# A change to a kernel

A Trainium2 kernel in Tile for eight cores. Each change is traced through the code before it is run; then its result is given, and at the end why.

## The kernel

This version passes the check below.

~~~python
import ml_dtypes
import numpy as np
import concourse.tile as tile
from concourse import mybir
BF = mybir.dt.bfloat16
F32 = mybir.dt.float32
ALU = mybir.AluOpType
ACTF = mybir.ActivationFunctionType
AX = mybir.AxisListType
ET = mybir.EngineType
NT = 8
UT = 2
NU = NT // UT
UW = UT * 128
NB = 2 * UT
E = 8
H = 16
NORM = 8 ** -0.5
EPS = 1e-5
def input_shard_spec():
    c8 = ("core_a", "core_b", "hbm")
    return {"x": (c8, None, None), "ctx_1024": (c8, None, None)}
def kernel(tc, ins, outs):
    nc = tc.nc
    x, ctx = ins["x"], ins["ctx_1024"]
    out = outs[0]
    ws = [ins["L0_xattn_Wq"], ins["L0_xattn_Wk"], ins["L0_xattn_Wv"]]
    rw, up_w, down_w = ins["L0_ffn_router_w"], ins["L0_ffn_up_w"], ins["L0_ffn_down_w"]
    eye = np.eye(128, dtype=np.float32)
    mk = np.zeros((128, 4, 64), np.float32)
    for p in range(128):
        mk[p, (p // 8) % 4, :] = 1.0
    cst = np.concatenate([eye, mk.reshape(128, 256)], axis=1)
    cst_d = nc.inline_tensor(cst.astype(ml_dtypes.bfloat16), name="cst")
    with (
        tc.sbuf_pool(name="per", bufs=1) as per,
        tc.sbuf_pool(name="wk", bufs=4) as wk,
        tc.psum_pool(name="pbig", bufs=2) as pbig,
        tc.psum_pool(name="psm", bufs=4) as psm,
    ):
        xs = [per.tile([128, UT, 128], BF, name=f"xs{u}") for u in range(NU)]
        cs = [per.tile([128, UT, 128], BF, name=f"cs{u}") for u in range(NU)]
        wsb = per.tile([128, 3, 128], BF, name="wsb")
        rwb = per.tile([128, E], BF, name="rwb")
        upb = [per.tile([128, 512], BF, name=f"up{e}") for e in range(E)]
        dnb = [per.tile([128, 4, 128], BF, name=f"down{e}") for e in range(E)]
        cb = per.tile([128, 384], BF, name="cb")
        xv = x.rearrange("b n d -> (b n) d").rearrange("(u t p) d -> u p t d", t=UT, p=128)
        cv = ctx.rearrange("b n d -> (b n) d").rearrange("(u p t) d -> u p t d", t=UT, p=128)
        zer = per.tile([128, 512], BF, name="zer")
        nc.vector.memset(zer[:], 0.0)
        for u in range(1, NU):
            nc.gpsimd.dma_start(out=xs[u][:], in_=xv[u])
        nc.scalar.dma_start(out=cs[0][:], in_=cv[0])
        nc.sync.dma_start(out=xs[0][:], in_=xv[0])
        nc.scalar.dma_start(out=wsb[:, 1, :], in_=ws[1][:, :])
        nc.sync.dma_start(out=cb[:], in_=cst_d[:, :])
        nc.sync.dma_start(out=wsb[:, 0, :], in_=ws[0][:, :])
        nc.sync.dma_start(out=cs[1][:], in_=cv[1])
        nc.sync.dma_start(out=wsb[:, 2, :], in_=ws[2][:, :])
        for u in range(2, NU):
            nc.sync.dma_start(out=cs[u][:], in_=cv[u])
        nc.sync.dma_start(out=rwb[:], in_=rw[:, :])
        for e in range(E):
            nc.sync.dma_start(out=upb[e][:], in_=up_w[e])
            nc.sync.dma_start(out=dnb[e][:], in_=down_w[e].rearrange("(p c) d -> p c d", c=4))
        ident = cb[:, 0:128]
        maskj = cb[:, 128:384].rearrange("p (j k) -> p j k", j=4)
        nc.scalar.preload_act_table_set("natural_log_exp_and_others")
        epst = per.tile([128, UT], F32, name="epst")
        nc.gpsimd.memset(epst[:], EPS)
        ebase = per.tile([128, UT, E], F32, name="ebase")
        nc.gpsimd.memset(ebase[:], float(np.e))
        mhalf = per.tile([128, UT], F32, name="mhalf")
        nc.gpsimd.memset(mhalf[:], -0.5)
        vx = [per.tile([128, NB, 8, 9], BF, name=f"vx{u}") for u in range(NU)]
        for u in range(NU):
            nc.gpsimd.memset(vx[u][:, :, :, 8:9], 1.0)
        wT = per.tile([128, 3, 128], BF, name="wT")
        h2 = [per.tile([128, UT, 128], F32, name=f"h2_{u}") for u in range(NU)]
        x2T = [per.tile([128, UW], BF, name=f"x2T{u}") for u in range(NU)]
        wg = [per.tile([128, UT, E], F32, name=f"wg{u}") for u in range(NU)]
        ys = [per.tile([128, UT, 128], BF, name=f"ys{u}") for u in range(NU)]
        def warm(n, w=512):
            pw = psm.tile([128, 512], F32, name="warm", tag="s")
            for _ in range(n):
                nc.tensor.matmul(pw[:, 0:w], lhsT=zer[:, 0:128], rhs=zer[:, 0:w], start=True, stop=True)
        def weights_t(i, eng):
            pw = psm.tile([128, 128], BF, name="pw", tag="s")
            nc.tensor.transpose(out=pw[:], in_=wsb[:, i, :], identity=ident)
            if eng is nc.scalar:
                nc.scalar.copy(wT[:, i, :], pw[:])
            else:
                eng.tensor_copy(wT[:, i, :], pw[:])
        def layernorm(src, dst, tag, fast):
            st = wk.tile([128, UT, 6], F32, name="st", tag=f"st{tag}")
            mv = wk.tile([128, UT, 2], F32, name="mv", tag=f"mv{tag}")
            for i in range(UT):
                nc.vector.bn_stats(out=st[:, i, :], in_=src[:, i, :])
            for i in range(UT):
                nc.vector.bn_aggr(out=mv[:, i, :], in_=st[:, i, :])
            rs = wk.tile([128, UT], F32, name="rs", tag=f"rs{tag}")
            if fast:
                nc.scalar.activation(rs[:], mv[:, :, 1], ACTF.Ln, bias=epst[:, 0:1])
                nc.scalar.activation(rs[:], rs[:], ACTF.Exp, scale=-0.5)
            else:
                nc.gpsimd.tensor_tensor(out=rs[:], in0=mv[:, :, 1], in1=epst[:], op=ALU.add)
                nc.gpsimd.tensor_tensor(out=rs[:], in0=rs[:], in1=mhalf[:], op=ALU.pow)
            def apply(eng):
                for i in range(UT):
                    eng.tensor_scalar(
                        out=dst[:, i, :], in0=src[:, i, :], scalar1=mv[:, i, 0:1], scalar2=rs[:, i:i + 1],
                        op0=ALU.subtract, op1=ALU.mult)
            return apply
        def transposed(src, dst, eng):
            pt = psm.tile([128, UW], BF, name="pt", tag="s")
            for i in range(UT):
                nc.tensor.transpose(out=pt[:, i * 128:(i + 1) * 128], in_=src[:, i, :], identity=ident)
            if eng is nc.scalar:
                nc.scalar.copy(dst, pt[:])
            else:
                eng.tensor_copy(dst, pt[:])
        unit = [dict() for _ in range(NU)]
        es = [per.tile([128, 4, NB, 2, 64], BF, name=f"es{u}") for u in range(NU)]
        def ln1(u):
            xn = unit[u]["xn"] = wk.tile([128, UT, 128], BF, name="xn")
            unit[u]["ap"] = layernorm(xs[u], xn, "a", u < 2)
        def ctr(u):
            cT = unit[u]["cT"] = wk.tile([128, UW], BF, name="cT")
            pt = psm.tile([128, UW], BF, name="pt", tag="s")
            for i in range(UT):
                nc.tensor.transpose(out=pt[:, i * 128:(i + 1) * 128], in_=cs[u][:, i, :], identity=ident)
            nc.vector.tensor_copy(
                cT[:].rearrange("p (b t q) -> p b t q", b=NB, t=UT), pt[:].rearrange("p (t b q) -> p b t q", t=UT, b=NB))
        def kproj(u):
            cT = unit[u]["cT"]
            pk = psm.tile([128, UW], F32, name="pk", tag="s")
            nc.tensor.matmul(pk[:], lhsT=wT[:, 1, :], rhs=cT[:], start=True, stop=True)
            kT = wk.tile([128, NB, 64], BF, name="kT")
            nc.vector.tensor_scalar_max(kT[:], pk[:].rearrange("p (b k) -> p b k", k=64), 0.0)
            km = unit[u]["km"] = wk.tile([128, NB, 4, 64], BF, name="km")
            nc.vector.tensor_tensor(
                out=km[:],
                in0=kT[:].unsqueeze(2).to_broadcast([128, NB, 4, 64]),
                in1=maskj.unsqueeze(1).to_broadcast([128, NB, 4, 64]),
                op=ALU.mult)
        def xtr(u, eng):
            xT = unit[u]["xT"] = wk.tile([128, UW], BF, name="xT")
            transposed(unit[u]["xn"], xT[:], eng)
        def qproj(u):
            pq = psm.tile([128, UW], F32, name="pq", tag="s")
            nc.tensor.matmul(pq[:], lhsT=wT[:, 0, :], rhs=unit[u]["xT"][:], start=True, stop=True)
            qT = unit[u]["qT"] = wk.tile([128, UW], BF, name="qT")
            nc.scalar.activation(qT[:], pq[:], ACTF.Relu)
        def vproj(u, eng):
            cT = unit[u]["cT"]
            pv = psm.tile([128, NB, 64], F32, name="pv", tag="s")
            wv = wT[:, 2, :].rearrange("p (r two d) -> p two r d", two=2, d=8)
            for b in range(NB):
                for hf in range(2):
                    nc.tensor.matmul(
                        pv[64 * hf:64 * hf + 64, b, :],
                        lhsT=cT[:, b * 64:(b + 1) * 64], rhs=wv[:, hf],
                        start=True, stop=True, tile_position=(0, 64 * hf))
            pvv = pv[:].rearrange("p b (r d) -> p b r d", d=8)
            if eng is nc.scalar:
                nc.scalar.activation(vx[u][:, :, :, 0:8], pvv, ACTF.Relu)
            else:
                eng.tensor_scalar_max(vx[u][:, :, :, 0:8], pvv, 0.0)
        def scores(u, s):
            km, qT = unit[u]["km"], unit[u]["qT"]
            sts = pbig.tile([128, 2, 512], F32, name="stp", tag="big")
            for b in range(NB):
                for jj in range(2):
                    for gg in range(2):
                        g = 2 * s + gg
                        c0 = (b * 2 + jj) * 64
                        nc.tensor.matmul(
                            sts[:, gg, c0:c0 + 64],
                            lhsT=km[32 * g:32 * g + 32, b, 2 * jj:2 * jj + 2, :],
                            rhs=qT[32 * g:32 * g + 32, b * 64:(b + 1) * 64],
                            start=True, stop=True, tile_position=(32 * g, 0))
            nc.scalar.activation(
                es[u][:, 2 * s:2 * s + 2].rearrange("p g b j q -> p g (b j q)"), sts[:], ACTF.Exp, scale=NORM)
        def rest(u):
            avs = [psm.tile([128, UT, 8, 9], F32, name="av", tag="s") for _ in range(2)]
            for i in range(UT):
                for pr in range(8):
                    for bp in range(2):
                        b = 2 * i + bp
                        for hf in range(2):
                            nc.tensor.matmul(
                                avs[hf][64 * bp:64 * bp + 64, i, pr],
                                lhsT=es[u][64 * hf:64 * hf + 64, pr // 2, b, pr % 2, :],
                                rhs=vx[u][64 * hf:64 * hf + 64, b, pr],
                                start=True, stop=True, tile_position=(64 * hf, 64 * bp))
            rec = wk.tile([128, 2, UT, 8], F32, name="rec")
            at = wk.tile([128, UT, 8, 2, 8], F32, name="at")
            for hf in range(2):
                nc.vector.reciprocal(rec[:, hf], avs[hf][:, :, :, 8])
            for hf in range(2):
                nc.vector.tensor_tensor(
                    out=at[:, :, :, hf], in0=avs[hf][:, :, :, 0:8],
                    in1=rec[:, hf].unsqueeze(3).to_broadcast([128, UT, 8, 8]), op=ALU.mult)
            nc.vector.tensor_tensor(
                out=h2[u][:], in0=at[:].rearrange("p i r f d -> p i (r f d)"), in1=xs[u][:], op=ALU.add)
            xn2 = wk.tile([128, UT, 128], BF, name="xn2")
            ap = layernorm(h2[u], xn2, "b", u < 2)
            yield
            ap(nc.vector)
            yield
            transposed(xn2, x2T[u][:], nc.vector)
            yield
            pr = psm.tile([128, UT, E], F32, name="pr", tag="s")
            for i in range(UT):
                nc.tensor.matmul(pr[:, i, :], lhsT=x2T[u][:, i * 128:(i + 1) * 128], rhs=rwb[:], start=True, stop=True)
            lg = wk.tile([128, UT, E], F32, name="lg")
            nc.vector.tensor_copy(lg[:], pr[:])
            m8 = wk.tile([128, UT, 8], F32, name="m8")
            for i in range(UT):
                nc.vector.max(out=m8[:, i, :], in_=lg[:, i, :])
            sh = wk.tile([128, UT, E], F32, name="sh")
            nc.vector.tensor_tensor(out=sh[:], in0=lg[:], in1=m8[:, :, 0:1].to_broadcast([128, UT, E]), op=ALU.subtract)
            ex = wk.tile([128, UT, E], F32, name="ex")
            nc.gpsimd.tensor_tensor(out=ex[:], in0=ebase[:], in1=sh[:], op=ALU.pow)
            yield
            sm = wk.tile([128, UT], F32, name="sm")
            eg = wk.tile([128, UT, E], F32, name="eg")
            for i in range(UT):
                nc.vector.scalar_tensor_tensor(
                    out=eg[:, i, :], in0=lg[:, i, :], scalar=m8[:, i, 3:4], in1=ex[:, i, :],
                    op0=ALU.is_ge, op1=ALU.mult, accum_out=sm[:, i:i + 1])
            nc.vector.reciprocal(sm[:], sm[:])
            nc.vector.tensor_tensor(out=wg[u][:], in0=eg[:], in1=sm[:].unsqueeze(2).to_broadcast([128, UT, E]), op=ALU.mult)
            yield
        hts = {}
        def up(u, e):
            upp = pbig.tile([128, 4, UW], F32, name="upp", tag="big")
            uc = upb[e][:].rearrange("p (h c) -> p c h", c=4)
            for c in range(4):
                nc.tensor.matmul(upp[:, c, :], lhsT=uc[:, c, :], rhs=x2T[u][:], start=True, stop=True)
            hT = hts[u, e] = wk.tile([128, 4, UW], BF, name="hT")
            nc.scalar.activation(hT[:], upp[:], ACTF.Gelu_apprx_tanh)
        def down(u, e):
            ph = hts.pop((u, e))
            dn = psm.tile([128, UT, 128], F32, name="dn", tag="s")
            for i in range(UT):
                for c in range(4):
                    nc.tensor.matmul(
                        dn[:, i, :], lhsT=ph[:, c, i * 128:(i + 1) * 128], rhs=dnb[e][:, c, :],
                        start=c == 0, stop=c == 3)
            for i in range(UT):
                dst = ys[u] if e == E - 1 else h2[u]
                nc.vector.scalar_tensor_tensor(
                    out=dst[:, i, :], in0=dn[:, i, :], scalar=wg[u][:, i, e:e + 1], in1=h2[u][:, i, :],
                    op0=ALU.mult, op1=ALU.add)
        with tc.manual_schedule(engines={ET.PE, ET.Activation, ET.DVE}):
            rs = [rest(u) for u in range(NU)]
            V, S, P = nc.vector, nc.scalar, nc.gpsimd
            warm(4)
            ln1(0)
            weights_t(1, S)
            ctr(0)
            weights_t(0, S)
            unit[0]["ap"](V)
            kproj(0)
            xtr(0, S)
            ln1(1)
            weights_t(2, S)
            qproj(0)
            unit[1]["ap"](V)
            xtr(1, V)
            scores(0, 0)
            ctr(1)
            scores(0, 1)
            kproj(1)
            qproj(1)
            ln1(2)
            unit[2]["ap"](P)
            vproj(0, V)
            scores(1, 0)
            ctr(2)
            kproj(2)
            xtr(2, V)
            ln1(3)
            unit[3]["ap"](P)
            qproj(2)
            scores(1, 1)
            next(rs[0])
            scores(2, 0)
            ctr(3)
            kproj(3)
            vproj(1, V)
            next(rs[0])
            xtr(3, V)
            qproj(3)
            scores(2, 1)
            next(rs[0])
            scores(3, 0)
            next(rs[0])
            next(rs[1])
            vproj(2, V)
            next(rs[1])
            scores(3, 1)
            vproj(3, V)
            place = {0: [1], 1: [0, 1], 5: [1]}
            for v in range(2, NU):
                for d in (2, 4, 5, 6, 10):
                    place.setdefault(8 * (v - 2) + d, []).append(v)
            LAG = 2
            steps = [(u, e) for u in range(NU) for e in range(E)]
            for n in range(len(steps) + LAG):
                if n < len(steps):
                    up(*steps[n])
                if n >= LAG:
                    down(*steps[n - LAG])
                for v in place.get(n, []):
                    next(rs[v])
        every = [per.tile([128, 8, UW], BF, name=f"every{u}") for u in range(NU)]
        ov = out.rearrange("b n d -> (b n) d").rearrange("(r u t p) d -> u p r t d", u=NU, t=UT, p=128)
        with tc.collective(replica_groups=[list(range(8))], shared_outs=[t[:] for t in every], sems=NU) as cc:
            for u in range(NU):
                cc.remote_dma_broadcast_einops(
                    every[u][:], ys[u][:].rearrange("p t d -> p (t d)"), remote_sem=cc.sems[u], repeat="R p f -> S p R f")
            for u in range(NU):
                cc.wait_inc(cc.sems[u], 16, acquire=[every[u][:]])
                ev = every[u][:].rearrange("p r (t d) -> p r t d", t=UT)
                for t in range(UT):
                    nc.sync.dma_start(out=ov[u][:, :, t], in_=ev[:, :, t])
~~~

## The check

Each version is built for the chip and then run in the instruction-level simulator with its race detector on. The run must end, and the outputs must be finite and agree with the reference within bounds. A version can fail by a data race, a semaphore race, a deadlock, NaN or inf, wrong values, a read of memory that it has not written, or a refusal by the build. The simulator fills memory that was never written with NaN and refuses most reads of bytes that still belong to an earlier tile. Tile gives a tile its slot at its first write; tiles of one tag take their slots in the order in which the code first writes them, while other ready work may be reordered; a deadlock over slots is found when the kernel is built.

## Change 1, to the kernel above

~~~diff
--- before.py
+++ after.py
@@ -20,6 +20,84 @@
 def input_shard_spec():
     c8 = ("core_a", "core_b", "hbm")
     return {"x": (c8, None, None), "ctx_1024": (c8, None, None)}
+class Plan:
+    OUT = {"PE": 0.2, "ACT": 0.16, "DVE": 0.13, "POOL": 0.2, "LOAD": 0.0}
+    OWN = {"PE": 0.0, "ACT": 0.1, "DVE": 0.055, "POOL": 0.1, "LOAD": 0.0}
+    def __init__(self, slots):
+        self.ops, self.slots = {}, slots
+    def add(self, name, eng, dur, deps, fn=None, take=(), free=(), after=()):
+        self.ops[name] = dict(eng=eng, dur=dur, deps=list(deps), fn=fn, take=list(take), free=list(free), after=list(after))
+    def order(self, filler=None):
+        ops = self.ops
+        succ = {n: [] for n in ops}
+        for n, o in ops.items():
+            for d in o["deps"] + o["after"]:
+                succ[d].append(n)
+        rank = {}
+        def path(n):
+            if n not in rank:
+                o = ops[n]
+                rank[n] = o["dur"] + max(
+                    [path(m) + (self.OWN if ops[m]["eng"] == o["eng"] else self.OUT)[o["eng"]] for m in succ[n]], default=0.0)
+            return rank[n]
+        for n in ops:
+            path(n)
+        end, free_at, seq = {}, {}, []
+        engine = {}
+        taken = {k: [] for k in self.slots}
+        todo = set(ops)
+        def ready(n):
+            o = ops[n]
+            t = engine.get(o["eng"], 0.0)
+            for d in o["deps"]:
+                if d not in end:
+                    return None
+                t = max(t, end[d] + (self.OWN if ops[d]["eng"] == o["eng"] else self.OUT)[ops[d]["eng"]])
+            for d in o["after"]:
+                if d not in end:
+                    return None
+                t = max(t, end[d])
+            need = {}
+            for kind, _ in o["take"]:
+                need[kind] = need.get(kind, 0) + 1
+            for kind, k in need.items():
+                have = len(taken[kind])
+                for i in range(have, have + k):
+                    if i >= self.slots[kind]:
+                        key = taken[kind][i - self.slots[kind]]
+                        if key not in free_at:
+                            return None
+                        t = max(t, free_at[key])
+            return t
+        while todo:
+            best = None
+            for n in todo:
+                t = ready(n)
+                if t is None:
+                    continue
+                key = (t, -rank[n], n)
+                if best is None or key < best[0]:
+                    best = (key, n)
+            (t, _, _), n = best
+            o = ops[n]
+            alt = None
+            for m in todo:
+                if m != n and ops[m]["eng"] == o["eng"] and rank[m] > rank[n]:
+                    tm = ready(m)
+                    if tm is not None and tm - t < 0.3 * o["dur"] and (alt is None or rank[m] > rank[alt[0]]):
+                        alt = (m, tm)
+            if alt:
+                n, t = alt
+                o = ops[n]
+            todo.discard(n)
+            end[n] = t + o["dur"]
+            engine[o["eng"]] = end[n]
+            for kind, k in o["take"]:
+                taken[kind].append(k)
+            for k in o["free"]:
+                free_at[k] = end[n] + self.OUT[o["eng"]]
+            seq.append((t, len(seq), n))
+        return [(t, n) for t, _, n in sorted(seq)]
 def kernel(tc, ins, outs):
     nc = tc.nc
     x, ctx = ins["x"], ins["ctx_1024"]
@@ -49,17 +127,16 @@
         cv = ctx.rearrange("b n d -> (b n) d").rearrange("(u p t) d -> u p t d", t=UT, p=128)
         zer = per.tile([128, 512], BF, name="zer")
         nc.vector.memset(zer[:], 0.0)
-        for u in range(1, NU):
-            nc.gpsimd.dma_start(out=xs[u][:], in_=xv[u])
         nc.scalar.dma_start(out=cs[0][:], in_=cv[0])
         nc.sync.dma_start(out=xs[0][:], in_=xv[0])
         nc.scalar.dma_start(out=wsb[:, 1, :], in_=ws[1][:, :])
         nc.sync.dma_start(out=cb[:], in_=cst_d[:, :])
         nc.sync.dma_start(out=wsb[:, 0, :], in_=ws[0][:, :])
-        nc.sync.dma_start(out=cs[1][:], in_=cv[1])
-        nc.sync.dma_start(out=wsb[:, 2, :], in_=ws[2][:, :])
-        for u in range(2, NU):
+        for u in range(1, NU):
+            nc.sync.dma_start(out=xs[u][:], in_=xv[u])
             nc.sync.dma_start(out=cs[u][:], in_=cv[u])
+            if u == 1:
+                nc.sync.dma_start(out=wsb[:, 2, :], in_=ws[2][:, :])
         nc.sync.dma_start(out=rwb[:], in_=rw[:, :])
         for e in range(E):
             nc.sync.dma_start(out=upb[e][:], in_=up_w[e])
@@ -85,76 +162,74 @@
             pw = psm.tile([128, 512], F32, name="warm", tag="s")
             for _ in range(n):
                 nc.tensor.matmul(pw[:, 0:w], lhsT=zer[:, 0:128], rhs=zer[:, 0:w], start=True, stop=True)
-        def weights_t(i, eng):
-            pw = psm.tile([128, 128], BF, name="pw", tag="s")
+        T = {}
+        def evac(eng, dst, src):
+            if eng == "ACT":
+                nc.scalar.copy(dst, src)
+            else:
+                nc.vector.tensor_copy(dst, src)
+        def relu(eng, dst, src):
+            if eng == "ACT":
+                nc.scalar.activation(dst, src, ACTF.Relu)
+            else:
+                nc.vector.tensor_scalar_max(dst, src, 0.0)
+        def w_tr(i):
+            pw = T["pw", i] = psm.tile([128, 128], BF, name="pw", tag="s")
             nc.tensor.transpose(out=pw[:], in_=wsb[:, i, :], identity=ident)
-            if eng is nc.scalar:
-                nc.scalar.copy(wT[:, i, :], pw[:])
-            else:
-                eng.tensor_copy(wT[:, i, :], pw[:])
-        def layernorm(src, dst, tag, fast):
+        def ln_stats(u, tag, src):
+            mv = T["mv" + tag, u] = wk.tile([128, UT, 2], F32, name="mv", tag=f"mv{tag}")
             st = wk.tile([128, UT, 6], F32, name="st", tag=f"st{tag}")
-            mv = wk.tile([128, UT, 2], F32, name="mv", tag=f"mv{tag}")
             for i in range(UT):
                 nc.vector.bn_stats(out=st[:, i, :], in_=src[:, i, :])
             for i in range(UT):
                 nc.vector.bn_aggr(out=mv[:, i, :], in_=st[:, i, :])
-            rs = wk.tile([128, UT], F32, name="rs", tag=f"rs{tag}")
-            if fast:
+        def ln_rstd(u, tag, eng):
+            mv = T["mv" + tag, u]
+            rs = T["rs" + tag, u] = wk.tile([128, UT], F32, name="rs", tag=f"rs{tag}")
+            if eng == "ACT":
                 nc.scalar.activation(rs[:], mv[:, :, 1], ACTF.Ln, bias=epst[:, 0:1])
                 nc.scalar.activation(rs[:], rs[:], ACTF.Exp, scale=-0.5)
             else:
                 nc.gpsimd.tensor_tensor(out=rs[:], in0=mv[:, :, 1], in1=epst[:], op=ALU.add)
                 nc.gpsimd.tensor_tensor(out=rs[:], in0=rs[:], in1=mhalf[:], op=ALU.pow)
-            def apply(eng):
-                for i in range(UT):
-                    eng.tensor_scalar(
-                        out=dst[:, i, :], in0=src[:, i, :], scalar1=mv[:, i, 0:1], scalar2=rs[:, i:i + 1],
-                        op0=ALU.subtract, op1=ALU.mult)
-            return apply
-        def transposed(src, dst, eng):
-            pt = psm.tile([128, UW], BF, name="pt", tag="s")
+        def ln_apply(u, tag, src, eng):
+            mv, rs = T["mv" + tag, u], T["rs" + tag, u]
+            xn = T["xn" + tag, u] = wk.tile([128, UT, 128], BF, name="xn", tag=f"xn{tag}")
+            for i in range(UT):
+                (nc.vector if eng == "DVE" else nc.gpsimd).tensor_scalar(
+                    out=xn[:, i, :], in0=src[:, i, :], scalar1=mv[:, i, 0:1], scalar2=rs[:, i:i + 1],
+                    op0=ALU.subtract, op1=ALU.mult)
+        def tr(key, src):
+            pt = T[key] = psm.tile([128, UW], BF, name="pt", tag="s")
             for i in range(UT):
                 nc.tensor.transpose(out=pt[:, i * 128:(i + 1) * 128], in_=src[:, i, :], identity=ident)
-            if eng is nc.scalar:
-                nc.scalar.copy(dst, pt[:])
-            else:
-                eng.tensor_copy(dst, pt[:])
-        unit = [dict() for _ in range(NU)]
-        es = [per.tile([128, 4, NB, 2, 64], BF, name=f"es{u}") for u in range(NU)]
-        def ln1(u):
-            xn = unit[u]["xn"] = wk.tile([128, UT, 128], BF, name="xn")
-            unit[u]["ap"] = layernorm(xs[u], xn, "a", u < 2)
-        def ctr(u):
-            cT = unit[u]["cT"] = wk.tile([128, UW], BF, name="cT")
-            pt = psm.tile([128, UW], BF, name="pt", tag="s")
-            for i in range(UT):
-                nc.tensor.transpose(out=pt[:, i * 128:(i + 1) * 128], in_=cs[u][:, i, :], identity=ident)
+        def c_evac(u):
+            cT = T["cT", u] = wk.tile([128, UW], BF, name="cT")
             nc.vector.tensor_copy(
-                cT[:].rearrange("p (b t q) -> p b t q", b=NB, t=UT), pt[:].rearrange("p (t b q) -> p b t q", t=UT, b=NB))
-        def kproj(u):
-            cT = unit[u]["cT"]
-            pk = psm.tile([128, UW], F32, name="pk", tag="s")
-            nc.tensor.matmul(pk[:], lhsT=wT[:, 1, :], rhs=cT[:], start=True, stop=True)
-            kT = wk.tile([128, NB, 64], BF, name="kT")
-            nc.vector.tensor_scalar_max(kT[:], pk[:].rearrange("p (b k) -> p b k", k=64), 0.0)
-            km = unit[u]["km"] = wk.tile([128, NB, 4, 64], BF, name="km")
+                cT[:].rearrange("p (b t q) -> p b t q", b=NB, t=UT),
+                T["pc", u][:].rearrange("p (t b q) -> p b t q", t=UT, b=NB))
+        def x_evac(u, eng):
+            xT = T["xT", u] = wk.tile([128, UW], BF, name="xT")
+            evac(eng, xT[:], T["px", u][:])
+        def proj(key, i, rhs):
+            pk = T[key] = psm.tile([128, UW], F32, name="pk", tag="s")
+            nc.tensor.matmul(pk[:], lhsT=wT[:, i, :], rhs=rhs, start=True, stop=True)
+        def k_relu(u):
+            kT = T["kT", u] = wk.tile([128, NB, 64], BF, name="kT")
+            nc.vector.tensor_scalar_max(kT[:], T["pk", u][:].rearrange("p (b k) -> p b k", k=64), 0.0)
+        def k_mask(u):
+            km = T["km", u] = wk.tile([128, NB, 4, 64], BF, name="km")
             nc.vector.tensor_tensor(
                 out=km[:],
-                in0=kT[:].unsqueeze(2).to_broadcast([128, NB, 4, 64]),
+                in0=T["kT", u][:].unsqueeze(2).to_broadcast([128, NB, 4, 64]),
                 in1=maskj.unsqueeze(1).to_broadcast([128, NB, 4, 64]),
                 op=ALU.mult)
-        def xtr(u, eng):
-            xT = unit[u]["xT"] = wk.tile([128, UW], BF, name="xT")
-            transposed(unit[u]["xn"], xT[:], eng)
-        def qproj(u):
-            pq = psm.tile([128, UW], F32, name="pq", tag="s")
-            nc.tensor.matmul(pq[:], lhsT=wT[:, 0, :], rhs=unit[u]["xT"][:], start=True, stop=True)
-            qT = unit[u]["qT"] = wk.tile([128, UW], BF, name="qT")
-            nc.scalar.activation(qT[:], pq[:], ACTF.Relu)
-        def vproj(u, eng):
-            cT = unit[u]["cT"]
-            pv = psm.tile([128, NB, 64], F32, name="pv", tag="s")
+        def q_relu(u):
+            qT = T["qT", u] = wk.tile([128, UW], BF, name="qT")
+            nc.scalar.activation(qT[:], T["pq", u][:], ACTF.Relu)
+        def v_proj(u):
+            cT = T["cT", u]
+            pv = T["pv", u] = psm.tile([128, NB, 64], F32, name="pv", tag="s")
             wv = wT[:, 2, :].rearrange("p (r two d) -> p two r d", two=2, d=8)
             for b in range(NB):
                 for hf in range(2):
@@ -162,14 +237,11 @@
                         pv[64 * hf:64 * hf + 64, b, :],
                         lhsT=cT[:, b * 64:(b + 1) * 64], rhs=wv[:, hf],
                         start=True, stop=True, tile_position=(0, 64 * hf))
-            pvv = pv[:].rearrange("p b (r d) -> p b r d", d=8)
-            if eng is nc.scalar:
-                nc.scalar.activation(vx[u][:, :, :, 0:8], pvv, ACTF.Relu)
-            else:
-                eng.tensor_scalar_max(vx[u][:, :, :, 0:8], pvv, 0.0)
+        def v_relu(u, eng):
+            relu(eng, vx[u][:, :, :, 0:8], T["pv", u][:].rearrange("p b (r d) -> p b r d", d=8))
         def scores(u, s):
-            km, qT = unit[u]["km"], unit[u]["qT"]
-            sts = pbig.tile([128, 2, 512], F32, name="stp", tag="big")
+            km, qT = T["km", u], T["qT", u]
+            sts = T["st", u, s] = pbig.tile([128, 2, 512], F32, name="stp", tag="big")
             for b in range(NB):
                 for jj in range(2):
                     for gg in range(2):
@@ -180,10 +252,12 @@
                             lhsT=km[32 * g:32 * g + 32, b, 2 * jj:2 * jj + 2, :],
                             rhs=qT[32 * g:32 * g + 32, b * 64:(b + 1) * 64],
                             start=True, stop=True, tile_position=(32 * g, 0))
+        es = [per.tile([128, 4, NB, 2, 64], BF, name=f"es{u}") for u in range(NU)]
+        def expo(u, s):
             nc.scalar.activation(
-                es[u][:, 2 * s:2 * s + 2].rearrange("p g b j q -> p g (b j q)"), sts[:], ACTF.Exp, scale=NORM)
-        def rest(u):
-            avs = [psm.tile([128, UT, 8, 9], F32, name="av", tag="s") for _ in range(2)]
+                es[u][:, 2 * s:2 * s + 2].rearrange("p g b j q -> p g (b j q)"), T["st", u, s][:], ACTF.Exp, scale=NORM)
+        def values(u):
+            avs = T["av", u] = [psm.tile([128, UT, 8, 9], F32, name="av", tag="s") for _ in range(2)]
             for i in range(UT):
                 for pr in range(8):
                     for bp in range(2):
@@ -194,36 +268,38 @@
                                 lhsT=es[u][64 * hf:64 * hf + 64, pr // 2, b, pr % 2, :],
                                 rhs=vx[u][64 * hf:64 * hf + 64, b, pr],
                                 start=True, stop=True, tile_position=(64 * hf, 64 * bp))
+        def normalise(u):
+            avs = T["av", u]
             rec = wk.tile([128, 2, UT, 8], F32, name="rec")
-            at = wk.tile([128, UT, 8, 2, 8], F32, name="at")
+            at = T["at", u] = wk.tile([128, UT, 8, 2, 8], F32, name="at")
             for hf in range(2):
                 nc.vector.reciprocal(rec[:, hf], avs[hf][:, :, :, 8])
             for hf in range(2):
                 nc.vector.tensor_tensor(
                     out=at[:, :, :, hf], in0=avs[hf][:, :, :, 0:8],
                     in1=rec[:, hf].unsqueeze(3).to_broadcast([128, UT, 8, 8]), op=ALU.mult)
+        def residual(u):
             nc.vector.tensor_tensor(
-                out=h2[u][:], in0=at[:].rearrange("p i r f d -> p i (r f d)"), in1=xs[u][:], op=ALU.add)
-            xn2 = wk.tile([128, UT, 128], BF, name="xn2")
-            ap = layernorm(h2[u], xn2, "b", u < 2)
-            yield
-            ap(nc.vector)
-            yield
-            transposed(xn2, x2T[u][:], nc.vector)
-            yield
-            pr = psm.tile([128, UT, E], F32, name="pr", tag="s")
+                out=h2[u][:], in0=T["at", u][:].rearrange("p i r f d -> p i (r f d)"), in1=xs[u][:], op=ALU.add)
+        def x2_evac(u):
+            evac("DVE", x2T[u][:], T["p2", u][:])
+        def router(u):
+            pr = T["pr", u] = psm.tile([128, UT, E], F32, name="pr", tag="s")
             for i in range(UT):
                 nc.tensor.matmul(pr[:, i, :], lhsT=x2T[u][:, i * 128:(i + 1) * 128], rhs=rwb[:], start=True, stop=True)
-            lg = wk.tile([128, UT, E], F32, name="lg")
-            nc.vector.tensor_copy(lg[:], pr[:])
-            m8 = wk.tile([128, UT, 8], F32, name="m8")
+        def gate_a(u):
+            lg = T["lg", u] = wk.tile([128, UT, E], F32, name="lg")
+            nc.vector.tensor_copy(lg[:], T["pr", u][:])
+            m8 = T["m8", u] = wk.tile([128, UT, 8], F32, name="m8")
             for i in range(UT):
                 nc.vector.max(out=m8[:, i, :], in_=lg[:, i, :])
-            sh = wk.tile([128, UT, E], F32, name="sh")
+            sh = T["sh", u] = wk.tile([128, UT, E], F32, name="sh")
             nc.vector.tensor_tensor(out=sh[:], in0=lg[:], in1=m8[:, :, 0:1].to_broadcast([128, UT, E]), op=ALU.subtract)
-            ex = wk.tile([128, UT, E], F32, name="ex")
-            nc.gpsimd.tensor_tensor(out=ex[:], in0=ebase[:], in1=sh[:], op=ALU.pow)
-            yield
+        def gate_exp(u):
+            ex = T["ex", u] = wk.tile([128, UT, E], F32, name="ex")
+            nc.gpsimd.tensor_tensor(out=ex[:], in0=ebase[:], in1=T["sh", u][:], op=ALU.pow)
+        def gate_b(u):
+            lg, m8, ex = T["lg", u], T["m8", u], T["ex", u]
             sm = wk.tile([128, UT], F32, name="sm")
             eg = wk.tile([128, UT, E], F32, name="eg")
             for i in range(UT):
@@ -232,90 +308,96 @@
                     op0=ALU.is_ge, op1=ALU.mult, accum_out=sm[:, i:i + 1])
             nc.vector.reciprocal(sm[:], sm[:])
             nc.vector.tensor_tensor(out=wg[u][:], in0=eg[:], in1=sm[:].unsqueeze(2).to_broadcast([128, UT, E]), op=ALU.mult)
-            yield
-        hts = {}
         def up(u, e):
-            upp = pbig.tile([128, 4, UW], F32, name="upp", tag="big")
+            upp = T["up", u, e] = pbig.tile([128, 4, UW], F32, name="upp", tag="big")
             uc = upb[e][:].rearrange("p (h c) -> p c h", c=4)
             for c in range(4):
                 nc.tensor.matmul(upp[:, c, :], lhsT=uc[:, c, :], rhs=x2T[u][:], start=True, stop=True)
-            hT = hts[u, e] = wk.tile([128, 4, UW], BF, name="hT")
-            nc.scalar.activation(hT[:], upp[:], ACTF.Gelu_apprx_tanh)
+        def gelu(u, e):
+            hT = T["hT", u, e] = wk.tile([128, 4, UW], BF, name="hT")
+            nc.scalar.activation(hT[:], T["up", u, e][:], ACTF.Gelu_apprx_tanh)
         def down(u, e):
-            ph = hts.pop((u, e))
-            dn = psm.tile([128, UT, 128], F32, name="dn", tag="s")
+            ph = T["hT", u, e]
+            dn = T["dn", u, e] = psm.tile([128, UT, 128], F32, name="dn", tag="s")
             for i in range(UT):
                 for c in range(4):
                     nc.tensor.matmul(
                         dn[:, i, :], lhsT=ph[:, c, i * 128:(i + 1) * 128], rhs=dnb[e][:, c, :],
                         start=c == 0, stop=c == 3)
+        def add_up(u, e):
             for i in range(UT):
                 dst = ys[u] if e == E - 1 else h2[u]
                 nc.vector.scalar_tensor_tensor(
-                    out=dst[:, i, :], in0=dn[:, i, :], scalar=wg[u][:, i, e:e + 1], in1=h2[u][:, i, :],
+                    out=dst[:, i, :], in0=T["dn", u, e][:, i, :], scalar=wg[u][:, i, e:e + 1], in1=h2[u][:, i, :],
                     op0=ALU.mult, op1=ALU.add)
-        with tc.manual_schedule(engines={ET.PE, ET.Activation, ET.DVE}):
-            rs = [rest(u) for u in range(NU)]
-            V, S, P = nc.vector, nc.scalar, nc.gpsimd
-            warm(4)
-            ln1(0)
-            weights_t(1, S)
-            ctr(0)
-            weights_t(0, S)
-            unit[0]["ap"](V)
-            kproj(0)
-            xtr(0, S)
-            ln1(1)
-            weights_t(2, S)
-            qproj(0)
-            unit[1]["ap"](V)
-            xtr(1, V)
-            scores(0, 0)
-            ctr(1)
-            scores(0, 1)
-            kproj(1)
-            qproj(1)
-            ln1(2)
-            unit[2]["ap"](P)
-            vproj(0, V)
-            scores(1, 0)
-            ctr(2)
-            kproj(2)
-            xtr(2, V)
-            ln1(3)
-            unit[3]["ap"](P)
-            qproj(2)
-            scores(1, 1)
-            next(rs[0])
-            scores(2, 0)
-            ctr(3)
-            kproj(3)
-            vproj(1, V)
-            next(rs[0])
-            xtr(3, V)
-            qproj(3)
-            scores(2, 1)
-            next(rs[0])
-            scores(3, 0)
-            next(rs[0])
-            next(rs[1])
-            vproj(2, V)
-            next(rs[1])
-            scores(3, 1)
-            vproj(3, V)
-            place = {0: [1], 1: [0, 1], 5: [1]}
-            for v in range(2, NU):
-                for d in (2, 4, 5, 6, 10):
-                    place.setdefault(8 * (v - 2) + d, []).append(v)
-            LAG = 2
-            steps = [(u, e) for u in range(NU) for e in range(E)]
-            for n in range(len(steps) + LAG):
-                if n < len(steps):
-                    up(*steps[n])
-                if n >= LAG:
-                    down(*steps[n - LAG])
-                for v in place.get(n, []):
-                    next(rs[v])
+        pl = Plan({"s": 4, "big": 2, "h": 4})
+        add = pl.add
+        def op(name, eng, dur, deps, fn, *args, **kw):
+            add(name, eng, dur, deps, lambda: fn(*args), **kw)
+        for name, t in dict(x0=2.4, c0=2.7, wk=3.2, cb=3.2, wq=3.6, x1=4.2, c1=4.7, wv=5.2, x2=5.6, c2=6.1, x3=6.6, c3=7.1, rw=7.6).items():
+            add(name, "L" + name, t, [])
+        for k in range(16):
+            add(f"wf{k}", f"Lf{k}", 8 + 0.55 * k, [])
+        pl.OUT.update({o["eng"]: 0.0 for o in pl.ops.values()})
+        pl.OWN.update({o["eng"]: 0.0 for o in pl.ops.values()})
+        add("table0", "ACT", 2.9, [])
+        op("warm", "PE", 3.6, [], warm, 7)
+        for i, (n, c) in enumerate([("wq", "ACT"), ("wk", "ACT"), ("wv", "ACT")]):
+            op(f"t{n}", "PE", 0.08, ["cb", n], w_tr, i, take=[("s", f"p{n}")], after=["warm"])
+            op(f"e{n}", c, 0.16, [f"t{n}"] + (["table0"] if c == "ACT" else []), lambda i=i, c=c: evac(c, wT[:, i, :], T["pw", i][:]), free=[f"p{n}"])
+        for u in range(NU):
+            fast = u < 2
+            op(f"st{u}", "DVE", 0.66, [f"x{u}"], ln_stats, u, "a", xs[u])
+            if fast:
+                op(f"rs{u}", "ACT", 0.43, [f"st{u}", "table0"], ln_rstd, u, "a", "ACT")
+                op(f"ap{u}", "DVE", 0.45, [f"rs{u}"], ln_apply, u, "a", xs[u], "DVE")
+            else:
+                op(f"rs{u}", "POOL", 0.93, [f"st{u}"], ln_rstd, u, "a", "POOL")
+                op(f"ap{u}", "POOL", 1.53, [f"rs{u}"], ln_apply, u, "a", xs[u], "POOL")
+            op(f"tc{u}", "PE", 0.16, [f"c{u}", "cb"], tr, ("pc", u), cs[u], take=[("s", f"pc{u}")], after=["warm"])
+            op(f"ec{u}", "DVE", 0.2, [f"tc{u}"], c_evac, u, free=[f"pc{u}"])
+            op(f"k{u}", "PE", 0.16, [f"ec{u}", "ewk"], lambda u=u: proj(("pk", u), 1, T["cT", u][:]), take=[("s", f"pk{u}")])
+            op(f"ek{u}", "DVE", 0.33, [f"k{u}"], k_relu, u, free=[f"pk{u}"])
+            op(f"km{u}", "DVE", 0.6, [f"ek{u}"], k_mask, u)
+            op(f"tx{u}", "PE", 0.16, [f"ap{u}", "cb"], lambda u=u: tr(("px", u), T["xna", u]), take=[("s", f"px{u}")])
+            xe = "ACT" if u == 0 else "DVE"
+            op(f"ex{u}", xe, 0.264 if u == 0 else 0.2, [f"tx{u}"], x_evac, u, xe, free=[f"px{u}"])
+            op(f"q{u}", "PE", 0.16, [f"ex{u}", "ewq"], lambda u=u: proj(("pq", u), 0, T["xT", u][:]), take=[("s", f"pq{u}")])
+            op(f"eq{u}", "ACT", 0.264, [f"q{u}"], q_relu, u, free=[f"pq{u}"])
+            op(f"v{u}", "PE", 0.3, [f"ec{u}", "ewv"], v_proj, u, take=[("s", f"pv{u}")])
+            op(f"ev{u}", "DVE", 0.33, [f"v{u}"], v_relu, u, "DVE", free=[f"pv{u}"])
+            for s in range(2):
+                op(f"s{u}{s}", "PE", 0.47, [f"eq{u}", f"km{u}"], scores, u, s, take=[("big", f"s{u}{s}")])
+                last = [f"e{u}0"] if s else ([f"e{u - 1}1"] if u else [])
+                op(f"e{u}{s}", "ACT", 0.904, [f"s{u}{s}"], expo, u, s, free=[f"s{u}{s}"], after=last)
+        early = [u for u in range(NU) if u < 2]
+        add("table1", "ACT", 1.28, [f"e{NU - 1}1"] + [f"rt{u}" for u in early])
+        for u in range(NU):
+            op(f"av{u}", "PE", 0.65, [f"e{u}0", f"e{u}1", f"ev{u}"], values, u, take=[("s", f"va{u}"), ("s", f"vb{u}")])
+            op(f"no{u}", "DVE", 0.8, [f"av{u}"], normalise, u, free=[f"va{u}", f"vb{u}"])
+            op(f"h{u}", "DVE", 0.34, [f"no{u}"], residual, u)
+            op(f"su{u}", "DVE", 0.66, [f"h{u}"], ln_stats, u, "b", h2[u])
+            if u in early:
+                op(f"rt{u}", "ACT", 0.43, [f"su{u}"], ln_rstd, u, "b", "ACT")
+            else:
+                op(f"rt{u}", "POOL", 0.93, [f"su{u}"], ln_rstd, u, "b", "POOL")
+            op(f"aq{u}", "DVE", 0.51, [f"rt{u}"], ln_apply, u, "b", h2[u], "DVE")
+            op(f"t2{u}", "PE", 0.16, [f"aq{u}"], lambda u=u: tr(("p2", u), T["xnb", u]), take=[("s", f"p2{u}")])
+            op(f"y2_{u}", "DVE", 0.2, [f"t2{u}"], x2_evac, u, free=[f"p2{u}"])
+            op(f"r{u}", "PE", 0.06, [f"y2_{u}", "rw"], router, u, take=[("s", f"pr{u}")])
+            op(f"ga{u}", "DVE", 0.55, [f"r{u}"], gate_a, u, free=[f"pr{u}"])
+            op(f"gx{u}", "POOL", 2.9, [f"ga{u}"], gate_exp, u)
+            op(f"gb{u}", "DVE", 0.62, [f"gx{u}"], gate_b, u)
+        steps = [(u, e) for u in range(NU) for e in range(E)]
+        for n, (u, e) in enumerate(steps):
+            op(f"u{n}", "PE", 0.52, [f"y2_{u}", f"wf{2 * e}"], up, u, e, take=[("big", f"u{n}")], after=[f"u{n - 1}"] if n else [f"s{NU - 1}1"])
+            op(f"g{n}", "ACT", 0.904, [f"u{n}", "table1"], gelu, u, e, take=[("h", f"h{n}")], free=[f"u{n}"], after=[f"g{n - 1}"] if n else [])
+            op(f"d{n}", "PE", 0.53, [f"g{n}", f"wf{2 * e + 1}"], down, u, e, take=[("s", f"d{n}")], free=[f"h{n}"], after=[f"d{n - 1}"] if n else [])
+            op(f"a{n}", "DVE", 0.53, [f"d{n}", f"gb{u}"], add_up, u, e, free=[f"d{n}"], after=[f"a{n - 1}"] if n else [])
+        with tc.manual_schedule(engines={ET.PE, ET.Activation, ET.DVE, ET.Pool}):
+            for _, n in pl.order():
+                if pl.ops[n]["fn"]:
+                    pl.ops[n]["fn"]()
         every = [per.tile([128, 8, UW], BF, name=f"every{u}") for u in range(NU)]
         ov = out.rearrange("b n d -> (b n) d").rearrange("(r u t p) d -> u p r t d", u=NU, t=UT, p=128)
         with tc.collective(replica_groups=[list(range(8))], shared_outs=[t[:] for t in every], sems=NU) as cc:
~~~

### Trace

1. The diff, hunk by hunk.
   - Hunk 1 adds `Plan`, a Python list scheduler with slot counts per kind.
   - Hunk 2 moves the loads of `xs[1..3]` from the GpSimd queue to sync, between the `cs` and `wsb` loads.
   - Hunk 3 splits `weights_t`, `layernorm`, `transposed`, `ctr`, `kproj`, `xtr` and `qproj` into producer and evacuation functions that pass tiles through dict `T` (tags `s`, `xna`, `xnb`, `mva`, `rsa`).
   - Hunks 4 to 6 do the same for `vproj`, `scores` and `rest`. Tag `big` holds the scores.
   - Hunk 7 splits `up` and `down`, builds the op graph with `{"s": 4, "big": 2, "h": 4}`, emits in `pl.order()` and adds `ET.Pool` to the manual engines.

2. The moved loads. The Trainium skill says a casting DMA is legal only from GpSimd. Does `nc.sync.dma_start(out=xs[u][:], in_=xv[u])` cast, given `setup_float32`? The unchanged line `nc.sync.dma_start(out=xs[0][:], in_=xv[0])` moves the same tensor into the same BF tile type on sync. `xs[1]` has the same two dtypes and the same [128,2,128] shape, so it has the same legality. All loads still precede every reader in program order.

3. Op names, since `self.ops[name]` would silently overwrite.
   - Loads are `x0..x3`, `c0..c3`, `wk`, `wq`, `wv`, `cb`, `rw` and `wf0..15`.
   - Evacuations are `ewq`, `ec0`, `ek0`, `ex0`, `eq0`, `ev0`, and `e00..e31` for exp.
   - Scores are `s00..s31`; statistics are `st0` and `su0`.
   - Transposes are `twq`, `tc0`, `tx0`, `t20..t23`.
   - Experts are `u0..u31`, `g0..g31`, `d0..d31`, `a0..a31`, beside `ap0`, `aq0`, `av0`, `ga0`, `gx0`, `gb0`.
   - Residuals are `h0..h3`. The slot keys `h0..h31` live in `free_at`, a different dict.
   
   No op name repeats. Slot keys `pwq`, `pc0`, `pk0`, `px0`, `pq0`, `pv0`, `va0`, `vb0`, `p20`, `pr0`, `d0`, `s00`, `u0` and `h0` are distinct too.

4. Late binding of closures. `op` wraps `lambda: fn(*args)` inside its own call, so each has its own `fn` and `args`. The inner lambdas bind `u=u` or `i=i, c=c`. `enumerate` gives wq=0, wk=1, wv=2, matching `ws`, `proj(..., 1, ...)` for k and `wT[:, 2]` for v.

5. Names in `T`. `ln_stats` writes `("mva",u)`; `ln_rstd` reads it and writes `("rsa",u)`; `ln_apply` writes `("xna",u)`, which the `tx` lambda reads. `("pc",u)`, `("px",u)`, `("p2",u)`, `("pk",u)` and `("pq",u)` are written by `tr` or `proj` under the names the evacuations read. `gate_b` reads `lg`, `m8`, `ex`, from `gate_a` and `gate_exp`. Each pair has an edge, for instance `gb` on `gx`, `gx` on `ga`.

6. Can sorting by `t` put a consumer before its producer? `ready` returns at least `end[d]` for every dep and after, and every duration is positive (the smallest is 0.06 for `r`), so a consumer's `t` exceeds the producer's `t`. Edges missing from the graph would matter: `k0` needs `ewk`, `q0` `ewq`, `v0` `ewv`; `s00` needs `eq0` and `km0`; `av0` needs `e00`, `e01`, `ev0`; `u0` needs `y2_0`; `a0` needs `gb0` and `d0`; `h0` precedes `a0` through `su0..gb0`. All are present. Accumulation into `h2` is kept by `a{n-1}`.

7. Slots of tag `s`. Does the sort change the take order? Every `s` and `big` take is on PE, every `h` take on ACT, and one engine's `t` never decreases, so the take order survives. First takes: `warm` holds a slot that the planner does not count. Real tile j is pool tile j+1, and the planner starts it only once planner tile j-4, which is pool tile j-3, is freed. For j=3 it waits on the warm tile, whose seven matmuls precede it on PE. `values` takes two, and `need` checks both. Each freeing op starts before the next taker, so it is emitted earlier.

8. Can the planner wedge (`best` is None), or the chip hang, over `big`? `e10` is after `e01`, so s10 and s20 holding both slots with s01 unplaced would lock. `s00` and `s01` share their deps and unit 0 is ready first. Takes 2 and 3 need `s00` and `s01` freed. For later ones, `s11` becomes ready with `s10` and ranks above `s20`, since its exp is earlier in the `after` chain. `u0` waits for `s31`. No inversion appears.

9. Could four `d` tiles fill `s` while their `a` waits on a gate whose router needs a slot? `a8` needs `gb1`, hence `r1`. `r1` is ready from `y2_1`, while `d8` also needs `u8` and `g8`. Rank of `r1` is about 0.06+0.2+0.55+0.13+2.9+0.2+0.62 plus the a-chain of 24×0.585, near 18.7; `d8` has about 14.8. At equal `t`, `r1` goes first. For unit 3, `r3` against `d24` has the same 4-unit lead. `d0..d3` may wait on `gb0`, but the remaining `gx0`, `gb0` take no slot. `h` frees through `d` in order, with four `wk` buffers behind it. That question closes too.

10. Other pools. Every other `wk` tag (`cT`, `km`, `xna`, `lg`, `at`, `sm`) is written four times against `bufs=4`, so never reused. `pbig` tiles are 4096 bytes, 2 banks × 2, plus `psm` 4 banks: 8 of 8, unchanged. SBUF shapes are unchanged.

11. Pool joins the manual order. Its ops are `rs2`, `ap2`, `rs3`, `ap3`, `rt2`, `rt3`, `gx0..3`, all SBUF only, none reading PSUM. The memsets of `epst`, `mhalf`, `ebase` and the ones column of `vx` come before the block. The in-place `rs` pair stays on the same partitions. The broadcasts are traced after the block and depend on `ys[u]`, written by `a7`, `a15`, `a23`, `a31`, so Pool has no cycle.

12. ACT order. `rt0` and `rt1` (Ln, Exp) precede `table1`, and every gelu follows it; this is speed only. Recursion in `path` runs to under a hundred levels, and every dep named exists in `succ`.

13. Weighing. The arithmetic and operands are unchanged, and the emitted order is a topological one that respects the slots. The riskiest new access is the reuse of `s` tiles by `d{n}` while `a{n-4}` waits for the gate. It is closed by `if key not in free_at: return None` together with `r{u}` outranking `d`. The forecast is a pass, with some doubt left in the hand-run ranks.

Verdict before the run: it passes the check (chance of passing: 87 in 100).

### Result

The version passed the check.

## Why change 1 passed

A near version deadlocked:

~~~text
concourse.bass_interp.DeadlockException: Deadlock detected!
Tile hT_1130 (needed by I-1131, InstActivation from kernel.py::318) is waiting for a slot of tag 'hT' (without tag= or offset=, a tile's tag is its name) of pool 'wk' (bufs=4); all of that tag's slots are held by hT_1055, hT_1076, hT_1094, hT_1112.
Tile upp_1144 (needed by I-1145, InstMatmult from kernel.py::315) is waiting for a slot of tag 'big' of pool 'pbig' (bufs=2); all of that tag's slots are held by upp_1114, upp_1132.
If the tiles on a line above must be live at the same time, raise bufs= for their tag or give some of them another tag.
[cut]
~~~

From that version to this one:

~~~diff
--- before.py
+++ after.py
@@ -331,5 +331,5 @@
                     out=dst[:, i, :], in0=T["dn", u, e][:, i, :], scalar=wg[u][:, i, e:e + 1], in1=h2[u][:, i, :],
                     op0=ALU.mult, op1=ALU.add)
-        pl = Plan({"s": 4, "big": 2})
+        pl = Plan({"s": 4, "big": 2, "h": 4})
         add = pl.add
         def op(name, eng, dur, deps, fn, *args, **kw):
@@ -392,6 +392,6 @@
         for n, (u, e) in enumerate(steps):
             op(f"u{n}", "PE", 0.52, [f"y2_{u}", f"wf{2 * e}"], up, u, e, take=[("big", f"u{n}")], after=[f"u{n - 1}"] if n else [f"s{NU - 1}1"])
-            op(f"g{n}", "ACT", 0.904, [f"u{n}", "table1"], gelu, u, e, free=[f"u{n}"], after=[f"g{n - 1}"] if n else [])
-            op(f"d{n}", "PE", 0.53, [f"g{n}", f"wf{2 * e + 1}"], down, u, e, take=[("s", f"d{n}")], after=[f"d{n - 1}"] if n else [])
+            op(f"g{n}", "ACT", 0.904, [f"u{n}", "table1"], gelu, u, e, take=[("h", f"h{n}")], free=[f"u{n}"], after=[f"g{n - 1}"] if n else [])
+            op(f"d{n}", "PE", 0.53, [f"g{n}", f"wf{2 * e + 1}"], down, u, e, take=[("s", f"d{n}")], free=[f"h{n}"], after=[f"d{n - 1}"] if n else [])
             op(f"a{n}", "DVE", 0.53, [f"d{n}", f"gb{u}"], add_up, u, e, free=[f"d{n}"], after=[f"a{n - 1}"] if n else [])
         with tc.manual_schedule(engines={ET.PE, ET.Activation, ET.DVE, ET.Pool}):
~~~

The place most likely to break is the cycle between tags `hT` and `big`. The near version held `hT` in a pool of four, but its plan had only `Plan({"s": 4, "big": 2})`. Nothing there stopped `g{n}` or later `u` ops from being ordered ahead of the `d` op that ends the life of an older `hT`.

Its build message shows the result. An activation needs `hT_1130` while four `hT` tiles are held. A matmul needs `upp_1144` while `upp_1114` and `upp_1132` hold both `big` slots. Likely the held `upp` tiles wait for their gelus, and the `d` matmul that would free an `hT` stands behind the blocked matmul on PE; the message does not name that matmul.

This version adds `"h": 4`, `take=[("h", f"h{n}")]` on gelu and `free=[f"h{n}"]` on down. So `ready` returns `None` for `g{n}` until `d{n-4}` is placed, and `u{n+2}` cannot take `big` before `g{n}` frees it. Every start is at or after `free_at`, so the order sorted by `t` puts `d{n-4}` before `g{n}` and before `u{n+2}`.

The rule, from the code and the message: in a manual order, the op that ends a slot's life must not stand behind one that waits for that slot. The original kernel had this from `LAG = 2`.

The trace in hindsight. The forecast was right. Steps 6 and 7 decided it: start times respect dependencies and slots.
- Step 13, "The riskiest new access is the reuse of `s` tiles": the near run deadlocked on `hT` against `big`. Step 9 gave `hT` one sentence.
- Step 9, "`d8` has about 14.8": 0.53 + 0.2 + 24×0.53 + 23×0.055 = 14.715. The lead over `r1` at 18.70 is 3.985, so its order stands.

Step 2 rested on dtypes that are not printed. The pass settles the doubts about planner wedging, Pool order and the moved loads for this check; nothing was run on a chip.

To carry over. When a hand order becomes a planned one under manual scheduling, list every reused pool tag and check that the planner counts it with a take at its first write and a free at its last reader.
